# A change to a kernel

A Trainium2 kernel in raw Bass. Each change is traced through the code before it is run; then its result is given, and at the end why.

## The inputs

From the reference program:

~~~python
kernel_name = 'mk_sandwich_d1_jaxref_r4_7fc7d1'
_drawn_inputs = setup_inputs
def setup_inputs(seed: int=0):
    np.random.seed(seed)
    _w = jnp.asarray
    def _L0_attn_setup():
        import jax, jax.numpy as jnp
        import numpy as np
        B, S, D = (2, 512, 256)
        H = 16
        HD = D // H
        SCALE = HD ** (-0.5)
        key = jax.random.key(seed)
        ks = jax.random.split(key, 9)
        init = lambda k, shape: jax.random.normal(k, shape, dtype=jnp.float32) * (1.0 / np.sqrt(shape[-1]))
        return {'x': jax.random.normal(ks[0], (B, S, D), dtype=jnp.float32), 'wq': init(ks[1], (D, D)), 'bq': jnp.zeros((D,), jnp.float32), 'wk': init(ks[2], (D, D)), 'bk': jnp.zeros((D,), jnp.float32), 'wv': init(ks[3], (D, D)), 'bv': jnp.zeros((D,), jnp.float32), 'wo': init(ks[4], (D, D)), 'bo': jnp.zeros((D,), jnp.float32)}
    _L0_attn_in = _L0_attn_setup()
    def _L0_ffn_setup():
        import jax, jax.numpy as jnp
        import numpy as np
        TOP_K = 2
        key = jax.random.key(seed)
        ks = jax.random.split(key, 6)
        B, S, D, E = (8, 1024, 256, 8)
        s = 1.0 / np.sqrt(D)
        return {'x': jax.random.normal(ks[0], (B, S, D), dtype=jnp.float32), 'Wr': jax.random.normal(ks[1], (D, E), dtype=jnp.float32) * s, 'br': jnp.zeros((E,), dtype=jnp.float32), 'W1': jax.random.normal(ks[2], (E, D, D), dtype=jnp.float32) * s, 'b1': jnp.zeros((E, D), dtype=jnp.float32), 'W2': jax.random.normal(ks[3], (E, D, D), dtype=jnp.float32) * s, 'b2': jnp.zeros((E, D), dtype=jnp.float32)}
    _L0_ffn_in = _L0_ffn_setup()
    _d = {'L0_attn_x': _L0_attn_in['x'], 'L0_attn_wq': _L0_attn_in['wq'], 'L0_attn_bq': _L0_attn_in['bq'], 'L0_attn_wk': _L0_attn_in['wk'], 'L0_attn_bk': _L0_attn_in['bk'], 'L0_attn_wv': _L0_attn_in['wv'], 'L0_attn_bv': _L0_attn_in['bv'], 'L0_attn_wo': _L0_attn_in['wo'], 'L0_attn_bo': _L0_attn_in['bo'], 'L0_ffn_Wr': _L0_ffn_in['Wr'], 'L0_ffn_br': _L0_ffn_in['br'], 'L0_ffn_W1': _L0_ffn_in['W1'], 'L0_ffn_b1': _L0_ffn_in['b1'], 'L0_ffn_W2': _L0_ffn_in['W2'], 'L0_ffn_b2': _L0_ffn_in['b2']}
    _x0 = _d['L0_attn_x']
    _d['L0_attn_x'] = jax.random.normal(jax.random.fold_in(jax.random.key(seed), 1), (4, 2048, 256), dtype=_x0.dtype)
    del _x0
    return _d
def setup_inputs(seed=0):
    import zlib
    import numpy as np
    out = dict(_drawn_inputs(seed))
    spreads = {'L0_attn_bq': (0.0, 0.1),
     'L0_attn_bk': (0.0, 0.1),
     'L0_attn_bv': (0.0, 0.1),
     'L0_attn_bo': (0.0, 0.1),
     'L0_ffn_br': (0.0, 0.1),
     'L0_ffn_b1': (0.0, 0.1),
     'L0_ffn_b2': (0.0, 0.1)}
    factors = {}
    for name, (base, spread) in spreads.items():
        noise = np.random.default_rng([zlib.crc32(name.encode()), seed]).standard_normal(out[name].shape)
        drawn = base * np.exp(spread * noise) if base else spread * noise
        out[name] = jnp.asarray(drawn.astype(out[name].dtype))
    for name, factor in factors.items():
        out[name] = (out[name] * factor).astype(out[name].dtype)
    return out
~~~

## The kernel

This version passes the check below. Parts that the changes do not touch are left out, as marked.

~~~python
from contextlib import ExitStack
import concourse.bass as bass
from concourse import mybir
F32 = mybir.dt.float32
BF16 = mybir.dt.bfloat16
I32 = mybir.dt.int32
ALU = mybir.AluOpType
ACT = mybir.ActivationFunctionType
AX = mybir.AxisListType
P = 128
B, S, D = 4, 2048, 256
H, HD = 16, 16
E = 8
KD = D // P
CH = 512
TT = CH // P
NC = S // CH
NT = S // P
HG = 4
NG = H // HG
VW = 32
EPS = 1e-5
SCALE = float(HD) ** -0.5
NEG = -1e30
SLOTS = [(0, 0), (0, 1), (1, 0), (0, 2), (1, 1), (2, 0)]
KR = HD * len(SLOTS)
class Chain:
    def __init__(self, eng, sem, base):
        self.eng, self.sem, self.base, self.n = eng, sem, base, 0
# ... lines 30 to 34 left out
LN_MARKS = 4
class LayerNorm:
    def __init__(self, nc, sb, name):
        self.nc = nc
        self.stats = sb(name + "_stats", [P, TT, 6], F32)
        self.tmp = sb(name + "_tmp", [P, 4, TT], F32)
        self.mean = sb(name + "_mean", [P, TT], F32)
        self.var = sb(name + "_var", [P, TT], F32)
        self.std = sb(name + "_std", [P, TT], F32)
        self.rstd = sb(name + "_rstd", [P, TT], F32)
    def variance(self, chain, src, var_done):
        v, st, tmp = self.nc.vector, self.stats, self.tmp
        for t in range(TT):
            last = v.bn_stats(st[:, t, :], src[:, t])
        chain.mark(last)
        chain.wait()
        v.tensor_tensor(tmp[:, 0, :], st[:, :, 1], st[:, :, 4], ALU.subtract)
        v.tensor_tensor(tmp[:, 1, :], st[:, :, 2], st[:, :, 5], ALU.add)
        chain.mark(v.tensor_tensor(tmp[:, 2, :], st[:, :, 1], st[:, :, 4], ALU.add))
        chain.wait()
        v.scalar_tensor_tensor(out=tmp[:, 3, :], in0=tmp[:, 0, :], scalar=float(D // 4), in1=tmp[:, 0, :],
                               op0=ALU.mult, op1=ALU.mult)
        chain.mark(v.tensor_scalar(self.mean[:, :], tmp[:, 2, :], 0.5, None, ALU.mult))
        chain.wait()
        v.tensor_tensor(self.var[:, :], tmp[:, 3, :], tmp[:, 1, :], ALU.add).then_inc(var_done, 1)
    def root(self, eps, std_done):
        self.nc.scalar.activation(self.std[:, :], self.var[:, :], ACT.Sqrt, bias=eps[:, 0:1],
                                  scale=1.0 / D).then_inc(std_done, 1)
    def normalise(self, chain, src, dst):
        v = self.nc.vector
        chain.mark(v.reciprocal(self.rstd[:, :], self.std[:, :]))
        chain.wait()
        for t in range(TT):
            last = v.tensor_scalar(dst[:, t], src[:, t], self.mean[:, t:t + 1], self.rstd[:, t:t + 1],
                                   ALU.subtract, ALU.mult)
        return last
class Constants:
    IDENT, EPS_SET, BUILT = 2, 3, 6 + E
    LOADS = 4
    def __init__(self, nc, ctx):
        def sb(name, shape, dt):
            return ctx.enter_context(nc.sbuf_tensor(name, shape, dt))
        self.nc = nc
        self.ident = sb("ident", [P, P], F32)
        self.identb = sb("identb", [P, P], BF16)
        self.above = sb("above", [P, P], BF16)
        self.eps = sb("eps", [P, 1], F32)
        self.place = sb("place", [1, E], F32)
        self.wo = sb("wo", [P, KD, D], F32)
        self.bo = sb("bo", [P, D], F32)
        self.wr = sb("wr", [P, KD, E], F32)
        self.br = sb("br", [1, E], F32)
        self.set = ctx.enter_context(nc.semaphore("const_set"))
        self.loaded = ctx.enter_context(nc.semaphore("const_loaded"))
    def build_first(self, pool):
        self.nc.gpsimd.memset(self.ident[:, :], 0.0).then_inc(self.set, 1)
        pool.wait_ge(self.set, 1)
        self.nc.gpsimd.affine_select(out=self.ident[:, :], in_=self.ident[:, :], compare_op=ALU.not_equal,
                                     fill=1.0, base=0, pattern=[[-1, P]], channel_multiplier=1
                                     ).then_inc(self.set, 1)
        self.nc.gpsimd.memset(self.eps[:, :], EPS).then_inc(self.set, 1)
    def build_rest(self, pool):
        self.nc.gpsimd.memset(self.above[:, :], 0.0).then_inc(self.set, 1)
        pool.wait_ge(self.set, 4)
        self.nc.gpsimd.tensor_copy(self.identb[:, :], self.ident[:, :]).then_inc(self.set, 1)
        self.nc.gpsimd.affine_select(out=self.above[:, :], in_=self.above[:, :], compare_op=ALU.is_ge, fill=NEG,
                                     base=0, pattern=[[-1, P]], channel_multiplier=1).then_inc(self.set, 1)
        for e in range(E):
            pool.wait_ge(self.set, 6 + e)
            self.nc.gpsimd.memset(self.place[:, e:e + 1], float(e - E)).then_inc(self.set, 1)
    def load(self, sp, ins):
        sp.dma_start(self.wo[:, :], ins["wo"].rearrange("(k p) n -> p k n", p=P)).then_inc(self.loaded, 16)
        sp.dma_start(self.wr[:, :], ins["wr"].rearrange("(k p) n -> p k n", p=P)).then_inc(self.loaded, 16)
        sp.dma_start(self.bo[:, :], ins["bo"].partition_broadcast(P)).then_inc(self.loaded, 16)
        sp.dma_start(self.br[:, :], ins["br"].unsqueeze(0)).then_inc(self.loaded, 16)
class Groups:
    LOADS = 2 * len(SLOTS) + 2
    def __init__(self, nc, ctx, qk_scr, v_scr):
        self.nc, self.qk_scr, self.v_scr = nc, qk_scr, v_scr
        self.qT = ctx.enter_context(nc.sbuf_tensor("g_qT", [P, 2, HG, S], BF16))
        self.kT = ctx.enter_context(nc.sbuf_tensor("g_kT", [P, 2, HG, S], BF16))
        self.vS = ctx.enter_context(nc.sbuf_tensor("g_v", [P, 2, NT, HG * VW], F32))
        self.loaded = [ctx.enter_context(nc.semaphore(f"g_loaded{p}")) for p in range(2)]
    def write_ones(self, done):
        self.nc.gpsimd.memset(self.kT[KR:KR + 1, :, :, :], 1.0).then_inc(done, 1)
    def load(self, sp, at, g):
        for t, buf in enumerate((self.qT, self.kT)):
            for s, slot in enumerate(SLOTS):
                sp.dma_start(buf[s * HD:(s + 1) * HD, g],
                             self.qk_scr[t, slot[t], bass.ds(at * HG * HD, HG * HD), :]
                             .rearrange("(h d) n -> d h n", d=HD)).then_inc(self.loaded[g], 16)
        for t in range(0, NT, NT // 2):
            sp.dma_start(self.vS[:, g, t:t + NT // 2], self.v_scr[bass.ds(at, 1), t * P:(t + NT // 2) * P]
                         .rearrange("a (t p) n -> p (a t) n", p=P)).then_inc(self.loaded[g], 16)
def stage_a(nc, ins, qk_scr, v_scr, consts, groups, shared):
    with ExitStack() as ctx:
        def sb(name, shape, dt):
            return ctx.enter_context(nc.sbuf_tensor(name, shape, dt))
        def pb(name, shape, dt):
            return ctx.enter_context(nc.psum_tensor(name, shape, dt))
        def sem(name):
            return ctx.enter_context(nc.semaphore(name))
# ... lines 137 to 140 left out
        bvb = sb("a_bv", [P, D], F32)
        room = 2 * TT * D
        x_sb, xn = (shared[:, i * room:(i + 1) * room].rearrange("p (b t d) -> p b t d", b=2, t=TT) for i in range(2))
        xT = shared[:, 2 * room:3 * room].rearrange("p (b k n) -> p b k n", b=2, k=KD)
        full, rest = (shared[:, i * room:(i + 1) * room].rearrange("p (i n) -> p i n", i=2 * KD) for i in (3, 4))
        parts = sb("a_parts", [P, 2, 2 * KD, 3, CH], BF16)
        v_sb = sb("a_v", [P, 2, TT, H * VW], F32)
        ln = LayerNorm(nc, sb, "a_ln")
        psT = pb("a_psT", [P, KD, CH], F32)
        psQK = pb("a_psQK", [P, 2 * KD, CH], F32)
        psV = pb("a_psV", [P, TT, D], F32)
        w_ld = sem("a_w_ld")
        x_ld = [sem(f"a_x_ld{p}") for p in range(2)]
# ... lines 154 to 166 left out
        v_done = sem("a_v_done")
        chunk_done = sem("a_chunk_done")
        stored = [sem(f"a_stored{p}") for p in range(2)]
        STORES = 2 * KD + NG
        x_t = ins["x"].rearrange("b (c t p) d -> (b c) p t d", p=P, t=TT)
        block = ctx.enter_context(nc.Block())
        def batches(eng, body):
            with eng.Fori(0, B - 1) as b:
                body(b, False)
            body(B - 1, True)
        @block.sync
        def _(sp):
            sp.dma_start(x_sb[:, 0], x_t[0]).then_inc(x_ld[0], 16)
            for i, name in enumerate(("wq", "wk", "wv")):
                sp.dma_start(w[:, i], ins[name].rearrange("(k p) n -> p k n", p=P)).then_inc(w_ld, 16)
            with nc.allow_non_contiguous_dma(reason="512 words of bias"):
                for i, name in enumerate(("bq", "bk")):
                    sp.dma_start(bqk[:, i], ins[name].rearrange("(k p) -> p k", p=P)).then_inc(w_ld, 16)
            sp.dma_start(bvb[:, :], ins["bv"].partition_broadcast(P)).then_inc(w_ld, 16)
            sp.dma_start(x_sb[:, 1], x_t[1]).then_inc(x_ld[1], 16)
            def body(b, last):
                for c in range(NC):
                    n = b * NC + c
                    p = c % 2
                    if not (last and c >= NC - 3):
                        sp.wait_ge(xn_done, n + 2)
                        load_x(n + 3, 1 - p)
                    sp.wait_ge(chunk_done, n + 1 + 1)
                    for t in range(2):
                        for m in range(KD):
                            sp.dma_start(qk_scr[t, :, bass.ds(b * D + m * P, P), c * CH:(c + 1) * CH]
                                         .rearrange("s p n -> p s n"),
                                         parts[:, p, t * KD + m]).then_inc(stored[p], 16)
                    for g in range(NG):
                        sp.dma_start(v_scr[bass.ds(b * NG + g, 1), c * CH:(c + 1) * CH, :]
                                     .rearrange("a (t p) n -> p (a t) n", p=P),
                                     v_sb[:, p, :, g * HG * VW:(g + 1) * HG * VW]).then_inc(stored[p], 16)
                    if last and c == 0:
                        for q in range(2):
                            sp.wait_ge(stored[q], 16 + 16 * STORES * NC // 2)
                        groups.load(sp, 0, 0)
            def load_x(n, p):
                sp.dma_start(x_sb[:, p], x_t[bass.ds(n, 1)].rearrange("a p t d -> p (a t) d")).then_inc(x_ld[p], 16)
            sp.wait_ge(xn_done, 1)
            load_x(2, 0)
            batches(sp, body)
            for p in range(2):
                sp.wait_ge(stored[p], 16 + 16 * STORES * B * NC // 2)
            consts.load(sp, ins)
        @block.gpsimd
        def _(pool):
            consts.build_first(pool)
            nc.gpsimd.memset(v_sb[:, :, :, :], 0.0).then_inc(v_set, 1)
            pool.wait_ge(v_set, 1)
            nc.gpsimd.memset(v_sb[:, :, :, :].rearrange("p b t (h e) -> p (b t h) e", e=VW)[:, :, HD:HD + 1],
                             1.0).then_inc(v_set, 1)
            pool.wait_ge(v_set, 2)
            groups.write_ones(v_set)
            pool.wait_ge(v_set, 3)
            consts.build_rest(pool)
        @block.vector
        def _(v):
            def variance(b, c):
                chain = Chain(v, chain_s, (b * NC + c) * LN_MARKS)
                v.wait_ge(x_ld[c % 2], (b * 2 + c // 2 + 1) * 16)
                ln.variance(chain, x_sb[:, c % 2], var_done)
                return chain
            def normalise(chain, b, c):
                v.wait_ge(std_done, b * NC + c + 1)
                ln.normalise(chain, x_sb[:, c % 2], xn[:, c % 2]).then_inc(xn_done, 1)
            def body(b, last):
                for c in range(NC):
                    n = b * NC + c
                    p = c % 2
                    after = (b, c + 2) if c + 2 < NC else None if last else (b + 1, c + 2 - NC)
                    if after:
                        chain = variance(*after)
                    v.wait_ge(chunk_done, n + 1)
                    v.wait_ge(hi_done, n + 1)
                    nc.vector.tensor_tensor(rest[:, :, :], full[:, :, :], parts[:, p, :, 0],
                                            ALU.subtract).then_inc(rest_done, 1)
                    if after:
                        normalise(chain, *after)
                    v.wait_ge(mid_done, n + 1)
                    nc.vector.tensor_tensor(parts[:, p, :, 2], rest[:, :, :], parts[:, p, :, 1], ALU.subtract)
                    v.wait_ge(v_done, n + 1)
                    for t in range(0, TT, 2):
                        ins_ = nc.vector.tensor_tensor(
                            v_sb[:, p, t:t + 2].rearrange("p t (h e) -> p t h e", e=VW)[:, :, :, 0:HD],
                            psV[:, t:t + 2].rearrange("p t (h e) -> p t h e", e=HD),
                            bvb[:, :].rearrange("p (h e) -> p h e", e=HD).unsqueeze(1).to_broadcast([P, 2, H, HD]),
                            ALU.add)
                    ins_.then_inc(chunk_done, 1)
            normalise(variance(0, 0), 0, 0)
            normalise(variance(0, 1), 0, 1)
            v.wait_ge(v_set, 2)
            v.wait_ge(w_ld, 6 * 16)
            nc.vector.tensor_scalar(bqs[:, :], bqk[:, 0], SCALE, None, ALU.mult).then_inc(b_scaled, 1)
            batches(v, body)
        @block.scalar
        def _(act):
            def root(b, c):
                act.wait_ge(var_done, b * NC + c + 1)
                ln.root(consts.eps, std_done)
            def copy_xT(b, c):
                act.wait_ge(turned, b * NC + c + 1)
                nc.scalar.copy(xT[:, c % 2], psT[:, :, :]).then_inc(xT_done, 1)
            def body(b, last):
                for c in range(NC):
                    n = b * NC + c
                    p = c % 2
                    after = None if last and c == NC - 1 else (b, c + 1) if c + 1 < NC else (b + 1, 0)
                    for i in range(2 * KD):
                        act.wait_ge(qk_done, n * 2 * KD + i + 1)
                        t, m = divmod(i, KD)
                        nc.scalar.activation(full[:, i], psQK[:, i], ACT.Identity,
                                             bias=bqs[:, m:m + 1] if t == 0 else bqk[:, 1, m:m + 1],
                                             scale=SCALE if t == 0 else 1.0).then_inc(full_s, 1)
                    if after:
                        copy_xT(*after)
                    act.wait_ge(stored[p], 16 + (b * 2 + c // 2) * 16 * STORES)
                    act.wait_ge(full_s, (n + 1) * 2 * KD)
                    nc.scalar.copy(parts[:, p, :, 0], full[:, :, :]).then_inc(hi_done, 1)
                    if c + 2 < NC:
                        root(b, c + 2)
                    elif not last:
                        root(b + 1, c + 2 - NC)
                    act.wait_ge(rest_done, n + 1)
                    nc.scalar.copy(parts[:, p, :, 1], rest[:, :, :]).then_inc(mid_done, 1)
            act.wait_ge(consts.set, consts.EPS_SET)
            for p in range(2):
                act.sem_inc(stored[p], 16)
            root(0, 0)
            root(0, 1)
            copy_xT(0, 0)
            act.wait_ge(b_scaled, 1)
            batches(act, body)
        @block.tensor
        def _(pe):
            def turn(b, c):
                pe.wait_ge(xn_done, b * NC + c + 1)
                for k in range(KD):
                    for t in range(TT):
                        ins_ = nc.tensor.transpose(psT[:, k, t * P:(t + 1) * P], xn[:, c % 2, t, k * P:(k + 1) * P],
                                                   ident[:, :])
                ins_.then_inc(turned, 1)
            def body(b, last):
                for c in range(NC):
                    n = b * NC + c
                    p = c % 2
                    pe.wait_ge(xT_done, n + 1)
                    for i in range(2 * KD):
                        t, m = divmod(i, KD)
                        for k in range(KD):
                            ins_ = nc.tensor.matmul(psQK[:, i], w[:, t, k, m * P:(m + 1) * P], xT[:, p, k],
                                                    start=(k == 0), stop=(k == KD - 1))
                        ins_.then_inc(qk_done, 1)
                    if c + 1 < NC:
                        turn(b, c + 1)
                    elif not last:
                        turn(b + 1, 0)
                    pe.wait_ge(chunk_done, n + 1)
                    for t in range(TT):
                        for k in range(KD):
                            ins_ = nc.tensor.matmul(psV[:, t], xT[:, p, k, t * P:(t + 1) * P], w[:, 2, k],
                                                    start=(k == 0), stop=(k == KD - 1))
                    ins_.then_inc(v_done, 1)
            pe.wait_ge(consts.set, consts.IDENT)
            pe.wait_ge(w_ld, 6 * 16)
            pe.sem_inc(chunk_done, 1)
            turn(0, 0)
            batches(pe, body)
GK = sum(TT * (c + 1) for c in range(NC))
BK = 2 * GK
KEY_STEPS = [(g, c, kt) for g in range(2) for c in range(NC) for kt in range(TT * (c + 1))]
PV_LAG = 2
BANKS = 3
PBUF = 4
NPAIR = B * NG // 2
CHUNKS = 2 * NC
SLOTS_OF_STEP = 3
# ... lines 348 to 368 left out
MAX_JOBS = max_jobs()
# ... lines 370 to 389 left out
def pair_jobs(done, until, even=None):
# ... lines 391 to 415 left out
QUICK = 1.2
MARGIN = 3
# ... lines 418 to 420 left out
LEAD = next(n for n in range(len(MAX_JOBS)) if in_time(pair_jobs(n, n + len(MAX_JOBS))))
N_LEAD = sum(x[1] == 0 for x in MAX_JOBS[:LEAD])
BODY_JOBS = pair_jobs(LEAD, LEAD + len(MAX_JOBS))
FIRST = next(n for n in range(LEAD + 1) if in_time(pair_jobs(n, LEAD + len(MAX_JOBS), BODY_JOBS)))
FIRST_JOBS = pair_jobs(FIRST, LEAD + len(MAX_JOBS), BODY_JOBS)
LEAD_JOBS = [x for x in MAX_JOBS[:FIRST] if x[1] == 0]
LAST_JOBS = pair_jobs(LEAD, len(MAX_JOBS))
N_BODY = sum(len(slot) for slots in BODY_JOBS for slot in slots)
assert N_BODY % BANKS == 0 and BK % PBUF == 0
def stage_b(nc, consts, groups, ctx_all):
    with ExitStack() as ctx:
        def sb(name, shape, dt):
            return ctx.enter_context(nc.sbuf_tensor(name, shape, dt))
        def pb(name, shape, dt):
            return ctx.enter_context(nc.psum_tensor(name, shape, dt))
        def sem(name):
            return ctx.enter_context(nc.semaphore(name))
# ... lines 438 to 459 left out
        LOADS = Groups.LOADS
        block = ctx.enter_context(nc.Block())
        def pairs(eng, body):
            body(0, FIRST_JOBS, False)
            with eng.Fori(1, NPAIR - 1) as it:
                body(it, BODY_JOBS, False)
            body(NPAIR - 1, LAST_JOBS, True)
# ... lines 467 to 469 left out
        def _(sp):
            def place_max(q, g, c, r):
                sp.wait_ge(ring_free, r + 1)
                for h in range(HG):
                    sp.dma_start(qT[KR:KR + 1, g % 2, h, c * CH:(c + 1) * CH].rearrange("o (q n) -> o q n", n=P),
                                 nmT[h * TT:(h + 1) * TT, c % 2, :]).then_inc(nm_ld[g % 2][c], 16)
            def body(it, steps, last):
                i = len(LEAD_JOBS) if steps is FIRST_JOBS else N_LEAD
                for j, slots in enumerate(steps):
                    for job in sum(slots, []):
                        if job[0] == "turn_max":
                            place_max(*job[1:], it * N_BODY + i)
                        i += 1
                    if j == GK + PV_LAG + 1 and not last:
                        sp.wait_ge(pv_done, it * BK + GK + PBUF)
                        groups.load(sp, it * 2 + 2, 0)
                if not last:
                    sp.wait_ge(pv_done, it * BK + BK + PBUF)
                    groups.load(sp, it * 2 + 3, 1)
            groups.load(sp, 1, 1)
            for r, job in enumerate(LEAD_JOBS):
                if job[0] == "turn_max":
                    place_max(*job[1:], r)
            pairs(sp, body)
        @block.gpsimd
        def _(pool):
            def body(it, steps, last):
                for j, (g, c, kt) in enumerate(KEY_STEPS):
                    i = kt - TT * c
                    if i >= 0:
                        pool.wait_ge(exp_done, it * 2 * BK + 2 * (j + 1) + 2)
                        pool.sem_inc(stood, 1)
                        tile = prob[:, j % PBUF, :, i * P:(i + 1) * P]
                        nc.gpsimd.affine_select(out=tile, in_=tile, compare_op=ALU.is_ge, fill=0.0, base=0,
                                                pattern=[[0, HG], [1, P]], channel_multiplier=-1
                                                ).then_inc(masked, 1)
            pairs(pool, body)
# ... lines 507 to 542 left out
            def body(it, steps, last):
                i = len(LEAD_JOBS) if steps is FIRST_JOBS else N_LEAD
                for slots in steps:
                    for job in sum(slots, []):
                        do(job, it * N_BODY + i, i % BANKS, it)
                        i += 1
# ... lines 549 to 553 left out
        def _(act):
            def body(it, steps, last):
                for j in range(BK + PV_LAG):
                    if j < BK:
                        g, c, kt = KEY_STEPS[j]
                        off = max(0, kt - TT * c) * P
                        act.wait_ge(pv_done, it * BK + j + 1 - PBUF + PBUF)
                        for s in range(2):
                            act.wait_ge(scored, it * 2 * BK + 2 * j + s + 1)
                            nc.scalar.activation(prob[:, j % PBUF, 2 * s:2 * s + 2, off:CH],
                                                 psS[:, 2 * s:2 * s + 2, off:CH], ACT.Exp).then_inc(exp_done, 1)
                    s = j - PV_LAG
                    if s >= 0 and ends_chunk(s):
                        g, c, _ = KEY_STEPS[s]
                        x = chunk_index(it, g, c)
                        act.wait_ge(pv_done, it * BK + s + 1 + PBUF)
                        act.wait_ge(out_turned, x - 1 + 2)
                        nc.scalar.copy(outT[:, c % 2], psO[:, :]).then_inc(out_copied, 1)
            act.sem_inc(exp_done, 2)
            act.sem_inc(out_copied, 1)
            pairs(act, body)
        @block.tensor
        def _(pe):
# ... lines 577 to 604 left out
            def body(it, steps, last):
                i = len(LEAD_JOBS) if steps is FIRST_JOBS else N_LEAD
                for j, slots in enumerate(steps):
                    for s in range(SLOTS_OF_STEP):
                        if s < 2 and j < BK:
                            g, c, kt = KEY_STEPS[j]
                            off = max(0, kt - TT * c) * P
                            if kt == 0 and s == 0:
                                pe.wait_ge(nm_ld[g][c], (it + 1) * 16 * HG)
                            pe.wait_ge(exp_done, it * 2 * BK + 2 * j + s - 1 + 2)
                            for h in (2 * s, 2 * s + 1):
                                ins_ = nc.tensor.matmul(psS[:, h, off:CH], kT[0:KR + 1, g, h, kt * P:(kt + 1) * P],
                                                        qT[0:KR + 1, g, h, c * CH + off:(c + 1) * CH],
                                                        start=True, stop=True)
                            ins_.then_inc(scored, 1)
                        jj = j - PV_LAG
                        if s == 2 and 0 <= jj < BK:
                            g, c, kt = KEY_STEPS[jj]
                            off = max(0, kt - TT * c) * P
                            if kt >= TT * c:
                                diag = sum(1 for (_, c2, k2) in KEY_STEPS[:jj + 1] if k2 >= TT * c2)
                                pe.wait_ge(masked, it * (2 * NT) + diag)
                            else:
                                pe.wait_ge(exp_done, it * 2 * BK + 2 * (jj + 1) + 2)
                            if kt == 0:
                                pe.wait_ge(out_copied, chunk_index(it, g, c) + 1)
                            for h in range(HG):
                                ins_ = nc.tensor.matmul(psO[h * VW:(h + 1) * VW, off:CH],
                                                        vS[:, g, kt, h * VW:(h + 1) * VW],
                                                        prob[:, jj % PBUF, h, off:CH],
                                                        start=(kt == 0), stop=(kt == TT * (c + 1) - 1))
                            ins_.then_inc(pv_done, 1)
                        for job in slots[s]:
                            do(job, it * N_BODY + i, i % BANKS, it)
                            i += 1
            pe.wait_ge(consts.set, consts.BUILT)
            pe.sem_inc(pv_done, PBUF)
            for r, job in enumerate(LEAD_JOBS):
                do(job, r, r % BANKS, 0)
            pairs(pe, body)
def wait_for(eng, sem, count):
    if not (isinstance(count, int) and count <= 0):
        eng.wait_ge(sem, count)
def stage_c(nc, ins, consts, ctx_all, out):
    with ExitStack() as ctx:
        def sb(name, shape, dt):
            return ctx.enter_context(nc.sbuf_tensor(name, shape, dt))
        def pb(name, shape, dt):
            return ctx.enter_context(nc.psum_tensor(name, shape, dt))
        def sem(name):
            return ctx.enter_context(nc.semaphore(name))
        ident, wo, wr, place = consts.ident, consts.wo, consts.wr, consts.place
        x_sb = sb("c_x", [P, 2, TT, D], F32)
        cc = sb("c_cc", [P, 2, KD, TT, P], F32)
        ccT = sb("c_ccT", [P, KD, CH], F32)
        attn = sb("c_attn", [P, TT, D], F32)
        x1 = sb("c_x1", [P, NC, TT, D], F32)
# ... lines 662 to 679 left out
        psA = pb("c_psA", [P, TT, D], F32)
        psH = pb("c_psH", [P, 2, CH], F32)
        psO = pb("c_psO", [P, TT, D], F32)
        x_ld = [sem(f"c_x_ld{p}") for p in range(2)]
        cc_ld = [sem(f"c_cc_ld{p}") for p in range(2)]
        ctx_turned = sem("c_ctx_turned")
        ccT_done = sem("c_ccT_done")
        a_done = sem("c_a_done")
# ... lines 688 to 708 left out
        out_done = sem("c_out_done")
        stored = [sem(f"c_stored{p}") for p in range(2)]
        W_LOADS = 4
        x_t = ins["x"].rearrange("b (c t p) d -> (b c) p t d", p=P, t=TT)
        out_t = out.rearrange("b (c t p) d -> (b c) p t d", p=P, t=TT)
        block = ctx.enter_context(nc.Block())
        def ahead(b, c, k):
            b, c = b + (c + k) // NC, (c + k) % NC
            n = b * NC + c
            return None if isinstance(n, int) and not 0 <= n < B * NC else (b, c, n)
        def steps(eng, step):
            for c in range(NC):
                step(-1, c)
            with eng.Fori(0, B - 1) as b:
                for c in range(NC):
                    step(b, c)
            for c in range(NC):
                step(B - 1, c)
        def to_route(b, c):
            if isinstance(b, int) and b == -1:
                return 0 if c == NC - 2 else None
            return b + 1 if c == NC - 1 and not (isinstance(b, int) and b == B - 1) else None
        @block.sync
        def _(sp):
            def load_x(n, p):
                sp.dma_start(x_sb[:, p], x_t[bass.ds(n, 1)].rearrange("a p t d -> p (a t) d")).then_inc(x_ld[p], 16)
            def chosen_experts():
                return [sp.value_load(chosen[0:1, i:i + 1], min_val=0, max_val=E - 1) for i in range(2)]
            def load_w1(b):
                sp.wait_ge(idx_done, b + 1)
                sp.sem_inc(stood, 1)
                e = chosen_experts()
                if not (isinstance(b, int) and b == 0):
                    sp.wait_ge(gelu_done, b * NC * 2 * KD + 2)
                for i in range(2):
                    sp.dma_start(w1e[:, i], ins["w1"][bass.ds(e[i], 1)].rearrange("a (k p) n -> p (a k) n", p=P)
                                 ).then_inc(w1_ld, 16)
                    with nc.allow_non_contiguous_dma(reason="256 words of bias"):
                        sp.dma_start(b1e[:, i], ins["b1"][bass.ds(e[i], 1)].rearrange("a (k p) -> p (a k)", p=P)
                                     ).then_inc(w1_ld, 16)
            def load_w2(b):
                sp.wait_ge(o_read, b * NC + 1)
                sp.sem_inc(stood, 1)
                e = chosen_experts()
                for i in range(2):
                    sp.dma_start(w2e[:, i], ins["w2"][bass.ds(e[i], 1)].rearrange("a (k p) n -> p (a k) n", p=P)
                                 ).then_inc(w2_ld, 16)
                    sp.dma_start(b2e[:, i], ins["b2"][bass.ds(e[i], 1)].rearrange("a d -> (a d)")
                                 .partition_broadcast(P)).then_inc(w2_ld, 16)
            def step(b, c):
                new = ahead(b, c, 4)
                if new and not (isinstance(b, int) and new[2] < 2):
                    sp.wait_ge(x1_done, new[2] - 1)
                    load_x(new[2], new[1] % 2)
                if to_route(b, c) is not None:
                    load_w1(to_route(b, c))
                if ahead(b, c, 0):
                    if c == 0:
                        load_w2(b)
                    n = b * NC + c
                    sp.wait_ge(out_done, n + 1)
                    sp.dma_start(out_t[bass.ds(n, 1)].rearrange("a p t d -> p (a t) d"), out_sb[:, c % 2]
                                 ).then_inc(stored[c % 2], 16)
            for n in range(2):
                load_x(n, n)
            steps(sp, step)
            for p in range(2):
                sp.wait_ge(stored[p], 16 + 16 * B * NC // 2)
        @block.gpsimd
        def _(pool):
            def load_ctx(b, c):
                for k in range(KD):
                    pool.dma_start(cc[:, c % 2, k], ctx_all[:, bass.ds((b * KD + k) * NT + c * TT, TT), :]
                                 ).then_inc(cc_ld[c % 2], 16)
            def step(b, c):
                new = ahead(b, c, 4)
                if new and not (isinstance(b, int) and new[2] < 2):
                    pool.wait_ge(ctx_turned, (new[2] - 1) * KD)
                    pool.sem_inc(stood, 1)
                    load_ctx(*new[:2])
            for n in range(2):
                load_ctx(0, n)
            steps(pool, step)
        @block.vector
        def _(v):
# ... lines 794 to 800 left out
            def add_attention(b, c, n):
                v.wait_ge(std_a, n + 1)
                ln_a.normalise(Chain(v, chain_a, n * LN_MARKS + LN_MARKS - 1), attn, attn).then_inc(norm_a, 1)
                v.wait_ge(norm_a, n + 1)
                v.wait_ge(x_ld[c % 2], (b * 2 + c // 2 + 1) * 16)
                nc.vector.tensor_tensor(x1[:, c], x_sb[:, c % 2], attn[:, :, :], ALU.add).then_inc(x1_done, 1)
                v.wait_ge(x1_done, n + 1)
                ln_x.variance(Chain(v, chain_x, n * LN_MARKS), x1[:, c], var_x)
# ... lines 809 to 856 left out
            def step(b, c):
                first = isinstance(b, int) and b == -1
                for k, part in ((2, normalise_x1), (1, route), (3, add_attention), (0, experts_end),
                                (4, take_projection), (2, route)):
                    which = ahead(b, c, k)
                    if part is route:
                        if to_route(b, c) is not None and (k == 2) == first:
                            route(to_route(b, c))
                    elif which:
                        part(*which)
# ... lines 867 to 873 left out
        def _(act):
            def copy_ctx(b, c, n):
                for k in range(KD):
                    act.wait_ge(ctx_turned, n * KD + k + 1)
                    nc.scalar.copy(ccT[:, k], psT[:, k]).then_inc(ccT_done, 1)
            def gelu(b, c, n):
                if c == 0:
                    act.wait_ge(w1_ld, (b + 1) * 16 * W_LOADS)
                for i in range(2 * KD):
                    e, m = divmod(i, KD)
                    act.wait_ge(h_done, n * 2 * KD + i + 1)
                    nc.scalar.activation(hT[:, e, m], psH[:, i % 2], ACT.Gelu, bias=b1e[:, e, m:m + 1]
                                         ).then_inc(gelu_done, 1)
            def root_x1(b, c, n):
                act.wait_ge(var_x, n + 1)
                ln_x.root(consts.eps, std_x)
            def copy_y(b, c, n):
                act.wait_ge(y_turned, n + 1)
                nc.scalar.copy(yT[:, :, c], psT[:, :, :]).then_inc(yT_done, 1)
            def root_attn(b, c, n):
                act.wait_ge(var_a, n + 1)
                ln_a.root(consts.eps, std_a)
            def root_ffn(b, c, n):
                act.wait_ge(var_f, n + 1)
                ln_f.root(consts.eps, std_f)
            def step(b, c):
                for k, part in ((0, gelu), (3, root_attn), (3, root_x1), (4, copy_ctx), (0, root_ffn), (2, copy_y)):
                    which = ahead(b, c, k)
                    if which:
                        part(*which)
            act.sem_inc(gelu_done, 2)
            steps(act, step)
        @block.tensor
        def _(pe):
            def turn_ctx(b, c, n):
                wait_for(pe, yT_done, n - 2)
                pe.wait_ge(cc_ld[c % 2], (b * 2 + c // 2 + 1) * 16 * KD)
                for k in range(KD):
                    for t in range(TT):
                        ins_ = nc.tensor.transpose(psT[:, k, t * P:(t + 1) * P], cc[:, c % 2, k, t], ident[:, :])
                    ins_.then_inc(ctx_turned, 1)
            def project(b, c, n):
                pe.wait_ge(ccT_done, (n + 1) * KD)
                wait_for(pe, a_read, n)
                if c == 3:
                    pe.wait_ge(idx_done, b + 1)
                for t in range(TT):
                    for k in range(KD):
                        ins_ = nc.tensor.matmul(psA[:, t], ccT[:, k, t * P:(t + 1) * P], wo[:, k],
                                                start=(k == 0), stop=(k == KD - 1))
                ins_.then_inc(a_done, 1)
            def turn_y(b, c, n):
                pe.wait_ge(y_done, n + 1)
                for k in range(KD):
# ... lines 928 to 940 left out
            def hidden(b, c, n):
# ... lines 942 to 944 left out
                for i in range(2 * KD):
                    e, m = divmod(i, KD)
                    pe.wait_ge(gelu_done, n * 2 * KD + i - 1 + 2)
                    for k in range(KD):
                        ins_ = nc.tensor.matmul(psH[:, i % 2], w1e[:, e, k, m * P:(m + 1) * P], yT[:, k, c],
                                                start=(k == 0), stop=(k == KD - 1))
                    ins_.then_inc(h_done, 1)
            def outer(b, c, n):
                if c == 0:
                    pe.wait_ge(w2_ld, (b + 1) * 16 * W_LOADS)
                pe.wait_ge(o_read, n + 1)
                for t in range(TT):
                    for i in range(2 * KD):
# ... lines 958 to 960 left out
                        ins_ = nc.tensor.matmul(psO[:, t], hT[:, e, m, t * P:(t + 1) * P], w2e[:, e, m],
                                                start=(i == 0), stop=(i == 2 * KD - 1))
                ins_.then_inc(o_done, 1)
            def step(b, c):
                first = isinstance(b, int) and b == -1
                for k, part in ((0, hidden), (1, score_experts), (0, outer), (4, turn_ctx), (2, turn_y),
                                (4, project), (2, score_experts)):
                    which = ahead(b, c, k)
                    if part is score_experts:
                        if to_route(b, c) is not None and (k == 2) == first:
                            score_experts(to_route(b, c), to_route(b, c) * NC)
                    elif which:
                        part(*which)
            pe.wait_ge(consts.loaded, 16 * consts.LOADS)
            steps(pe, step)
def program(nc, ins, out):
    qk_scr = nc.dram_tensor("qk_parts", (2, 3, B * D, S), BF16, kind="Internal").ap()
    v_scr = nc.dram_tensor("v_ones", (B * NG, S, HG * VW), F32, kind="Internal").ap()
    with ExitStack() as outer:
        shared = outer.enter_context(nc.sbuf_tensor("shared", [P, B * KD * NT * P], F32))
        ctx_all = shared[:, :].rearrange("p (n d) -> p n d", d=P)
        consts = Constants(nc, outer)
        with ExitStack() as ctx:
            groups = Groups(nc, ctx, qk_scr, v_scr)
            stage_a(nc, ins, qk_scr, v_scr, consts, groups, shared)
            stage_b(nc, consts, groups, ctx_all)
        stage_c(nc, ins, consts, ctx_all, out)
_NAMES = {"x": "L0_attn_x", "wq": "L0_attn_wq", "bq": "L0_attn_bq", "wk": "L0_attn_wk", "bk": "L0_attn_bk",
          "wv": "L0_attn_wv", "bv": "L0_attn_bv", "wo": "L0_attn_wo", "bo": "L0_attn_bo", "wr": "L0_ffn_Wr",
          "br": "L0_ffn_br", "w1": "L0_ffn_W1", "b1": "L0_ffn_b1", "w2": "L0_ffn_W2", "b2": "L0_ffn_b2"}
def kernel(**inputs):
# ... lines 992 to 997 left out
    for short, name in _NAMES.items():
        a = _np.ascontiguousarray(inputs[name])
        arrays[f"in_{name}"] = a
        aps[short] = nc.dram_tensor(f"in_{name}", a.shape, _mybir.dt.from_np(a.dtype), kind="ExternalInput").ap()
    out = nc.dram_tensor("out_0", (B, S, D), F32, kind="ExternalOutput").ap()
# ... lines 1003 to 1006 left out
~~~

## The check

Each version is built for the chip and then run in the instruction-level simulator with its race detector on. The run must end, and the outputs must be finite and agree with the reference within bounds. A version can fail by a data race, a semaphore race, a deadlock, NaN or inf, wrong values, a read of memory that it has not written, or a refusal by the build. The simulator fills memory that was never written with NaN and refuses most reads of bytes that still belong to an earlier tile.

## Change 1, to the kernel above

~~~diff
--- before.py
+++ after.py
@@ -107,6 +107,26 @@
         sp.dma_start(self.wr[:, :], ins["wr"].rearrange("(k p) n -> p k n", p=P)).then_inc(self.loaded, 16)
         sp.dma_start(self.bo[:, :], ins["bo"].partition_broadcast(P)).then_inc(self.loaded, 16)
         sp.dma_start(self.br[:, :], ins["br"].unsqueeze(0)).then_inc(self.loaded, 16)
+class Chunks:
+    def __init__(self, nc, ctx, ins, ctx_all):
+        self.ctx_all = ctx_all
+        self.x_t = ins["x"].rearrange("b (c t p) d -> (b c) p t d", p=P, t=TT)
+        self.x_sb = ctx.enter_context(nc.sbuf_tensor("c_x", [P, 2, TT, D], F32))
+        self.cc = ctx.enter_context(nc.sbuf_tensor("c_cc", [P, 2, KD, TT, P], F32))
+        self.x_ld = [ctx.enter_context(nc.semaphore(f"c_x_ld{p}")) for p in range(2)]
+        self.first_ld = ctx.enter_context(nc.semaphore("c_first_ld"))
+        self.cc_ld = [ctx.enter_context(nc.semaphore(f"c_cc_ld{p}")) for p in range(2)]
+    def load_x(self, eng, n, p):
+        eng.dma_start(self.x_sb[:, p], self.x_t[bass.ds(n, 1)].rearrange("a p t d -> p (a t) d")
+                      ).then_inc(self.x_ld[p], 16)
+    def load_ctx(self, eng, b, c, done):
+        for k in range(KD):
+            eng.dma_start(self.cc[:, c % 2, k], self.ctx_all[:, bass.ds((b * KD + k) * NT + c * TT, TT), :]
+                          ).then_inc(done, 16)
+    def load_first(self, eng):
+        for n in range(2):
+            self.load_ctx(eng, 0, n, self.first_ld)
+            self.load_x(eng, n, n)
 class Groups:
     LOADS = 2 * len(SLOTS) + 2
     def __init__(self, nc, ctx, qk_scr, v_scr):
@@ -143,8 +163,8 @@
         x_sb, xn = (shared[:, i * room:(i + 1) * room].rearrange("p (b t d) -> p b t d", b=2, t=TT) for i in range(2))
         xT = shared[:, 2 * room:3 * room].rearrange("p (b k n) -> p b k n", b=2, k=KD)
         full, rest = (shared[:, i * room:(i + 1) * room].rearrange("p (i n) -> p i n", i=2 * KD) for i in (3, 4))
+        v_sb = shared[:, 5 * room:5 * room + 2 * TT * H * VW].rearrange("p (b t n) -> p b t n", b=2, t=TT)
         parts = sb("a_parts", [P, 2, 2 * KD, 3, CH], BF16)
-        v_sb = sb("a_v", [P, 2, TT, H * VW], F32)
         ln = LayerNorm(nc, sb, "a_ln")
         psT = pb("a_psT", [P, KD, CH], F32)
         psQK = pb("a_psQK", [P, 2 * KD, CH], F32)
@@ -207,12 +227,12 @@
                         groups.load(sp, 0, 0)
             def load_x(n, p):
                 sp.dma_start(x_sb[:, p], x_t[bass.ds(n, 1)].rearrange("a p t d -> p (a t) d")).then_inc(x_ld[p], 16)
+            consts.load(sp, ins)
             sp.wait_ge(xn_done, 1)
             load_x(2, 0)
             batches(sp, body)
             for p in range(2):
                 sp.wait_ge(stored[p], 16 + 16 * STORES * B * NC // 2)
-            consts.load(sp, ins)
         @block.gpsimd
         def _(pool):
             consts.build_first(pool)
@@ -234,6 +254,15 @@
             def normalise(chain, b, c):
                 v.wait_ge(std_done, b * NC + c + 1)
                 ln.normalise(chain, x_sb[:, c % 2], xn[:, c % 2]).then_inc(xn_done, 1)
+            def add_v(n, p):
+                v.wait_ge(v_done, n + 1)
+                for t in range(0, TT, 2):
+                    ins_ = nc.vector.tensor_tensor(
+                        v_sb[:, p, t:t + 2].rearrange("p t (h e) -> p t h e", e=VW)[:, :, :, 0:HD],
+                        psV[:, t:t + 2].rearrange("p t (h e) -> p t h e", e=HD),
+                        bvb[:, :].rearrange("p (h e) -> p h e", e=HD).unsqueeze(1).to_broadcast([P, 2, H, HD]),
+                        ALU.add)
+                return ins_
             def body(b, last):
                 for c in range(NC):
                     n = b * NC + c
@@ -242,21 +271,20 @@
                     if after:
                         chain = variance(*after)
                     v.wait_ge(chunk_done, n + 1)
+                    if last and c == NC - 1:
+                        v.wait_ge(stored[p], 16 + (b * 2 + c // 2) * 16 * STORES)
+                        add_v(n, p)
                     v.wait_ge(hi_done, n + 1)
                     nc.vector.tensor_tensor(rest[:, :, :], full[:, :, :], parts[:, p, :, 0],
                                             ALU.subtract).then_inc(rest_done, 1)
                     if after:
                         normalise(chain, *after)
                     v.wait_ge(mid_done, n + 1)
-                    nc.vector.tensor_tensor(parts[:, p, :, 2], rest[:, :, :], parts[:, p, :, 1], ALU.subtract)
-                    v.wait_ge(v_done, n + 1)
-                    for t in range(0, TT, 2):
-                        ins_ = nc.vector.tensor_tensor(
-                            v_sb[:, p, t:t + 2].rearrange("p t (h e) -> p t h e", e=VW)[:, :, :, 0:HD],
-                            psV[:, t:t + 2].rearrange("p t (h e) -> p t h e", e=HD),
-                            bvb[:, :].rearrange("p (h e) -> p h e", e=HD).unsqueeze(1).to_broadcast([P, 2, H, HD]),
-                            ALU.add)
-                    ins_.then_inc(chunk_done, 1)
+                    low = nc.vector.tensor_tensor(parts[:, p, :, 2], rest[:, :, :], parts[:, p, :, 1], ALU.subtract)
+                    if last and c == NC - 1:
+                        low.then_inc(chunk_done, 1)
+                    else:
+                        add_v(n, p).then_inc(chunk_done, 1)
             normalise(variance(0, 0), 0, 0)
             normalise(variance(0, 1), 0, 1)
             v.wait_ge(v_set, 2)
@@ -427,7 +455,7 @@
 LAST_JOBS = pair_jobs(LEAD, len(MAX_JOBS))
 N_BODY = sum(len(slot) for slots in BODY_JOBS for slot in slots)
 assert N_BODY % BANKS == 0 and BK % PBUF == 0
-def stage_b(nc, consts, groups, ctx_all):
+def stage_b(nc, consts, groups, chunks, ctx_all):
     with ExitStack() as ctx:
         def sb(name, shape, dt):
             return ctx.enter_context(nc.sbuf_tensor(name, shape, dt))
@@ -491,6 +519,7 @@
                 if job[0] == "turn_max":
                     place_max(*job[1:], r)
             pairs(sp, body)
+            chunks.load_first(sp)
         @block.gpsimd
         def _(pool):
             def body(it, steps, last):
@@ -645,7 +674,7 @@
 def wait_for(eng, sem, count):
     if not (isinstance(count, int) and count <= 0):
         eng.wait_ge(sem, count)
-def stage_c(nc, ins, consts, ctx_all, out):
+def stage_c(nc, ins, consts, chunks, out):
     with ExitStack() as ctx:
         def sb(name, shape, dt):
             return ctx.enter_context(nc.sbuf_tensor(name, shape, dt))
@@ -654,8 +683,7 @@
         def sem(name):
             return ctx.enter_context(nc.semaphore(name))
         ident, wo, wr, place = consts.ident, consts.wo, consts.wr, consts.place
-        x_sb = sb("c_x", [P, 2, TT, D], F32)
-        cc = sb("c_cc", [P, 2, KD, TT, P], F32)
+        x_sb, cc, x_ld, cc_ld = chunks.x_sb, chunks.cc, chunks.x_ld, chunks.cc_ld
         ccT = sb("c_ccT", [P, KD, CH], F32)
         attn = sb("c_attn", [P, TT, D], F32)
         x1 = sb("c_x1", [P, NC, TT, D], F32)
@@ -680,8 +708,6 @@
         psA = pb("c_psA", [P, TT, D], F32)
         psH = pb("c_psH", [P, 2, CH], F32)
         psO = pb("c_psO", [P, TT, D], F32)
-        x_ld = [sem(f"c_x_ld{p}") for p in range(2)]
-        cc_ld = [sem(f"c_cc_ld{p}") for p in range(2)]
         ctx_turned = sem("c_ctx_turned")
         ccT_done = sem("c_ccT_done")
         a_done = sem("c_a_done")
@@ -709,7 +735,6 @@
         out_done = sem("c_out_done")
         stored = [sem(f"c_stored{p}") for p in range(2)]
         W_LOADS = 4
-        x_t = ins["x"].rearrange("b (c t p) d -> (b c) p t d", p=P, t=TT)
         out_t = out.rearrange("b (c t p) d -> (b c) p t d", p=P, t=TT)
         block = ctx.enter_context(nc.Block())
         def ahead(b, c, k):
@@ -730,8 +755,6 @@
             return b + 1 if c == NC - 1 and not (isinstance(b, int) and b == B - 1) else None
         @block.sync
         def _(sp):
-            def load_x(n, p):
-                sp.dma_start(x_sb[:, p], x_t[bass.ds(n, 1)].rearrange("a p t d -> p (a t) d")).then_inc(x_ld[p], 16)
             def chosen_experts():
                 return [sp.value_load(chosen[0:1, i:i + 1], min_val=0, max_val=E - 1) for i in range(2)]
             def load_w1(b):
@@ -759,7 +782,7 @@
                 new = ahead(b, c, 4)
                 if new and not (isinstance(b, int) and new[2] < 2):
                     sp.wait_ge(x1_done, new[2] - 1)
-                    load_x(new[2], new[1] % 2)
+                    chunks.load_x(sp, new[2], new[1] % 2)
                 if to_route(b, c) is not None:
                     load_w1(to_route(b, c))
                 if ahead(b, c, 0):
@@ -769,25 +792,17 @@
                     sp.wait_ge(out_done, n + 1)
                     sp.dma_start(out_t[bass.ds(n, 1)].rearrange("a p t d -> p (a t) d"), out_sb[:, c % 2]
                                  ).then_inc(stored[c % 2], 16)
-            for n in range(2):
-                load_x(n, n)
             steps(sp, step)
             for p in range(2):
                 sp.wait_ge(stored[p], 16 + 16 * B * NC // 2)
         @block.gpsimd
         def _(pool):
-            def load_ctx(b, c):
-                for k in range(KD):
-                    pool.dma_start(cc[:, c % 2, k], ctx_all[:, bass.ds((b * KD + k) * NT + c * TT, TT), :]
-                                 ).then_inc(cc_ld[c % 2], 16)
             def step(b, c):
                 new = ahead(b, c, 4)
                 if new and not (isinstance(b, int) and new[2] < 2):
                     pool.wait_ge(ctx_turned, (new[2] - 1) * KD)
                     pool.sem_inc(stood, 1)
-                    load_ctx(*new[:2])
-            for n in range(2):
-                load_ctx(0, n)
+                    chunks.load_ctx(pool, *new[:2], cc_ld[new[1] % 2])
             steps(pool, step)
         @block.vector
         def _(v):
@@ -897,7 +912,10 @@
                 act.wait_ge(var_f, n + 1)
                 ln_f.root(consts.eps, std_f)
             def step(b, c):
-                for k, part in ((0, gelu), (3, root_attn), (3, root_x1), (4, copy_ctx), (0, root_ffn), (2, copy_y)):
+                order = ((0, gelu), (3, root_attn), (3, root_x1), (4, copy_ctx), (0, root_ffn), (2, copy_y))
+                if isinstance(b, int) and b == -1:
+                    order = ((4, copy_ctx), (3, root_attn), (3, root_x1), (2, copy_y))
+                for k, part in order:
                     which = ahead(b, c, k)
                     if which:
                         part(*which)
@@ -907,7 +925,10 @@
         def _(pe):
             def turn_ctx(b, c, n):
                 wait_for(pe, yT_done, n - 2)
-                pe.wait_ge(cc_ld[c % 2], (b * 2 + c // 2 + 1) * 16 * KD)
+                if isinstance(b, int) and n < 2:
+                    pe.wait_ge(chunks.first_ld, 2 * 16 * KD)
+                else:
+                    pe.wait_ge(cc_ld[c % 2], (b * 2 + c // 2) * 16 * KD)
                 for k in range(KD):
                     for t in range(TT):
                         ins_ = nc.tensor.transpose(psT[:, k, t * P:(t + 1) * P], cc[:, c % 2, k, t], ident[:, :])
@@ -963,8 +984,10 @@
                 ins_.then_inc(o_done, 1)
             def step(b, c):
                 first = isinstance(b, int) and b == -1
-                for k, part in ((0, hidden), (1, score_experts), (0, outer), (4, turn_ctx), (2, turn_y),
-                                (4, project), (2, score_experts)):
+                order = ((0, hidden), (1, score_experts), (0, outer), (4, turn_ctx), (2, turn_y), (4, project))
+                if first:
+                    order = ((4, turn_ctx), (4, project), (2, turn_y), (2, score_experts))
+                for k, part in order:
                     which = ahead(b, c, k)
                     if part is score_experts:
                         if to_route(b, c) is not None and (k == 2) == first:
@@ -980,11 +1003,12 @@
         shared = outer.enter_context(nc.sbuf_tensor("shared", [P, B * KD * NT * P], F32))
         ctx_all = shared[:, :].rearrange("p (n d) -> p n d", d=P)
         consts = Constants(nc, outer)
+        chunks = Chunks(nc, outer, ins, ctx_all)
         with ExitStack() as ctx:
             groups = Groups(nc, ctx, qk_scr, v_scr)
             stage_a(nc, ins, qk_scr, v_scr, consts, groups, shared)
-            stage_b(nc, consts, groups, ctx_all)
-        stage_c(nc, ins, consts, ctx_all, out)
+            stage_b(nc, consts, groups, chunks, ctx_all)
+        stage_c(nc, ins, consts, chunks, out)
 _NAMES = {"x": "L0_attn_x", "wq": "L0_attn_wq", "bq": "L0_attn_bq", "wk": "L0_attn_wk", "bk": "L0_attn_bk",
           "wv": "L0_attn_wv", "bv": "L0_attn_bv", "wo": "L0_attn_wo", "bo": "L0_attn_bo", "wr": "L0_ffn_Wr",
           "br": "L0_ffn_br", "w1": "L0_ffn_W1", "b1": "L0_ffn_b1", "w2": "L0_ffn_W2", "b2": "L0_ffn_b2"}
~~~

### Trace

1. The hunks, in order.
 - `Chunks`: `c_x`, `c_cc`, `x_ld`, `cc_ld` and a new `first_ld`, plus load helpers.
 - Stage A: `v_sb` becomes a slice of `shared`.
 - Stage A sync: `consts.load` moves to the start.
 - Stage A vector: `add_v`, moved ahead of the split in the last chunk.
 - Stage B: `chunks.load_first(sp)` after the pairs.
 - Stage C: takes `chunks`; the first loads are removed; prologue orders change on scalar and tensor; `turn_ctx` waits change.
 - `program`: creates `chunks` in `outer`.

2. Does the slice fit, and is it disjoint? `shared` has 4·2·16·128 = 16384 words. `room` = 2·4·256 = 2048. `rest` ends at 10240 and `v_sb` takes 2·4·512 = 4096 words, ending at 14336. x, xn, xT, full and rest lie below 10240. The merged view `p (b t h) e` has strides 32, 512 and 2048, which merge evenly. Dim 0 still steps one row of `shared`. No overlap.

3. Does stage B overwrite `v_sb` through `ctx_all` while stores still read it? At the end of stage A sync waits `stored[p], 16 + 16 * STORES * B * NC // 2` for both parities, which is every store. That closes it.

4. Early `consts.load`: it reads only external inputs and writes `wo`, `wr`, `bo`, `br`, which no printed line of stages A or B touches. `loaded` reaches 4·16 = 64, which tensor awaits in stage C before its steps. Vector's uses of the biases lie in left-out lines.

5. `add_v` in the last chunk: b=3, c=3, n=15, p=1. Could it overwrite `v_sb[:, 1]` before chunk 13 is stored? It first waits `stored[1]` ≥ 16 + 7·16·8. Chunks 1, 3, ..., 13 are seven, with STORES = 4+4 = 8, so all their stores are needed. Chunk 15's stores cannot supply the count, since they wait `chunk_done` 17.

6. Can that order deadlock? `add_v` waits `v_done` 16. Tensor issues those matmuls after `chunk_done` 16, which vector gave for n=14, and after QK of chunk 15, which needs `xT_done` 16 from scalar's `copy_xT` in step 14. None of this needs `rest_done` 16. Scalar's `hi_done` needs the same stored count. No cycle.
 Does `low` announce `v_sb` too? The sync store waits n+2 = 17, and `low` gives the 17th (1 initial + 16). The skill's PSUM page states VectorE's queue is strict FIFO, and two other vector instructions, with cross-engine waits on `hi_done` and `mid_done`, stand between. FIFO issue alone is not a visibility fence on VectorE, but the increment comes from an instruction that completes after the earlier ones in this pipeline; in the ordinary path one increment on the second add likewise covers `low` and the first add.

7. `load_first` reads `ctx_all` at n = 0–7 (k=0) and 16–23 (k=1), written by pairs 0 and 1. Who orders the reads after the writes? The writer is in left-out vector job lines. Sync has waited `pv_done` through pair 6 (7·BK+PBUF) and, in `place_max`, `ring_free` ≥ r+1 for jobs with r far beyond those of pairs 1 and 2. Batch 0's output jobs precede those ring positions, since lag is a few steps or slots. Whether `ring_free` is raised by the very instruction that writes `ctx_all` is not printed. Writes still running for pair 7 land at n = 112–127, disjoint bytes.

8. Destinations: `c_x` and `c_cc` are allocated in `outer` before `groups`, so the loads may still be flying when stage B's tensors are freed, and nothing reuses those bytes. `first_ld` gets 2 chunks · KD 2 · 16 = 64, and `turn_ctx` waits `2 * 16 * KD` = 64 for n<2, the full total. `x_ld[p]` gets 16 each, as the unchanged vector wait expects.

9. `cc_ld` counts now start with n=2. For b=0, c=2: (0+1)·32 = 32, the first pool load on parity 0. For c=3: 32 on parity 1. For b=1, c=0: 64, the second on parity 0. Last, b=3, c=3: 7·32, the seventh. The pool load of n waits `ctx_turned` ≥ (n−1)·KD, so the slot's old chunk n−2 has been turned. In the runtime loop b is no int and takes the `else` branch with n ≥ 8; the int prologue gives n = 0–3. Correct in each.

10. Prologue on tensor: project now precedes turn_y. At step c it runs turn_ctx(c), project(c), turn_y(c−2). The parts left out had k=0, all None at b=−1; k=1 scoring never ran there. Does `project` at c=3 wait on something behind it? It waits `idx_done` 1, from route(0) at the end of vector's step c=2. That needs score_experts(0), tensor's last item in step 2, after turn_y(0). All precede step 3.
 `project(c)` waits `a_read` c, from take_projection(c−1) in vector's step c−1, and `ccT_done`, from `copy_ctx(c)`, now scalar's first item. turn_y(c−2) needs normalise_x1(c−2), whose root scalar made in step c−1. No cycle in printed waits.

11. Shared `psT` and `ccT`: turn_y now follows project's `ccT_done, (n + 1) * KD`, so the context copy has left `psT` first. turn_ctx(n) still waits `yT_done` n−2. `copy_ctx(c)` overwrites the single `ccT` only after `ctx_turned`, which tensor raises after project(c−1); the skill's tensor page says matmuls complete in program order. Scalar: `root_attn(c−1)` awaits take_projection(c−1), and `copy_y(c−2)` is still last. Interiors of turn_y, score_experts, route and take_projection are partly left out.

12. Space: stage A loses `a_v` (16 KiB) and gains `c_x`+`c_cc` (8+8 KiB), net zero. Stage B gains 16 KiB; printed sizes give shared 64, groups 80, constants about 4 and chunks 16, or about 164 KiB, with `prob` and others undeclared in view. If `prob` is fp32 (32 KiB) and `outT` 4 KiB, about 200 of the roughly 208 usable. The total cannot be formed. Stage C is unchanged.

13. Names: stage C's printed uses of `x_t` and `ctx_all` are gone; `x_sb`, `cc`, `x_ld`, `cc_ld` are rebound. The transpose still reads SBUF fp32.

14. Weighing: no printed line fails. The riskiest access is `load_first` reading `ctx_all` in stage B; sync's late `ring_free` and `pv_done` waits, a whole sequence of pairs after batch 0, close it. Residual risk is stage B's space and unseen score/turn_y guards. A pass is forecast.

Verdict before the run: it passes the check (chance of passing: 82 in 100).

### Result

The version passed the check.

## Why change 1 passed

A near version failed with a data race:

~~~text
RaceCondition: Single-core race (core 0)
WRITE(shared) without proper synchronization with prior op READ(shared) that updates a_stored1 to 864, but this WRITE only waited on a_stored1 >= 784. The prior op is SDMA packets on HWDGE queue of SP (qSPDynamicHW) engines 0,1,2,3,4,5,6,7,8,9,10,11,12,13,14,15 (#148 on engine 0).
Prior Instruction I-311 :  SP DMACopy out=[dt.float32@v_ones_set+3211264:[[128, 128], [16384, 4], [1, 128]]] in=[dt.float32@shared_set+12288:[[16384, 128], [512, 4], [1, 128]]] queue=qSPDynamicHW mode=Copy oob_is_err=True cce_op=AluOpType.bypass single_packet=False ant_dge_precooked=True  update:S[a_stored1]+=16
[cut]
~~~

From that version to this one:

~~~diff
--- before.py
+++ after.py
@@ -273,4 +273,5 @@
                     v.wait_ge(chunk_done, n + 1)
                     if last and c == NC - 1:
+                        v.wait_ge(stored[p], 16 + (b * 2 + c // 2) * 16 * STORES)
                         add_v(n, p)
                     v.wait_ge(hi_done, n + 1)
~~~

The place most easily broken is `add_v(n, p)` in the last chunk (n=15, p=1). It now runs before `v.wait_ge(hi_done, n + 1)`.

In the kernel before the change, the V adds followed that wait. Scalar raises `hi_done` only after `act.wait_ge(stored[p], 16 + (b * 2 + c // 2) * 16 * STORES)`, so `v_sb[:, 1]` was already free. The early `add_v` loses that cover, and the added `v.wait_ge(stored[p], ...)` restores it directly: b=3, c=3 and STORES=8 give 16 + 7·128 = 912, which is all stores of chunks 1, 3, ..., 13. Chunk 15's stores wait for `chunk_done` 17 and cannot fill the count.

The near version lacks only that line. Its message says the write waited on `a_stored1 >= 784` = 16 + 6·128, the count scalar required for chunk 13. The read that raises the count to 864 is chunk 13's fifth store, its first V store: four Q/K stores bring 848. `shared_set+12288` is 10240 + 2048, the start of `v_sb[:, 1]`. The message prints the write as WRITE(shared); that it is `add_v` follows from the one differing line, since the other writes of vector in that chunk come after `hi_done`, which scalar raises only after a count of 912.

The deciding rule comes from code and message: before a compute instruction rewrites a buffer, its engine must know the DMAs reading it complete, for instance by its own wait for their full count or, as `hi_done` gives in the ordinary path, by a signal from an engine that has waited for it.

On a chip. No chip run of this version is shown, and a pass in the simulator leaves that open.

The trace in hindsight. The forecast was right. Step 5 decided it, with the right count of 16 + 7·16·8 = 912.

Two steps hold false words. Step 6 says "two other vector instructions" stand between the adds and `low`; with `after` None only one does, the `rest` subtract. Step 9 says "n ≥ 8" for the runtime loop; its first trip, b=0 and c=0, takes `ahead(b, c, 4)` to n=4, so n ≥ 4. Neither changes the finding.

Steps 7, 10, 11 and 12 rested partly on left-out lines: the writer of `ctx_all`, the scoring and routing parts, and stage B's sizes. The pass settles those doubts for the simulator and the build.

To carry over. When a write to a double buffer is moved ahead of a cross-engine wait, check whether that wait was what carried the buffer's store count, and recount the direct wait that takes its place.
